# Batch-conditioned linear layer, top-1 expert routing, ReLU FFN with residual

A Trainium2 kernel in raw Bass, and a series of changes to it. Each change is traced through the code, then its result is given.

The kernel mixes a conditioned weight per batch, projects the 2048 tokens, picks one of eight experts per token by the largest gate logit, and runs a two-layer ReLU network over 23 slot tiles sorted by expert, of which at least 16 are used. Weights arrive as 32 chunks on the sync engine's DMA queue; the scalar and vector engines split each chunk into fp16 high and low halves in `wsp`, whose last twelve places first hold `x16`, `condw` and `xT`. The projected rows and the original rows go to `both_rows` in HBM, from which the GPSIMD queue gathers each slot tile into a ring of six buffers and scatters the results to `out`. The tensor engine transposes gathered rows and runs both layers with hi/lo products accumulated in PSUM banks that the scalar engine seeds with the biases. All ordering is explicit: counting semaphores between engines, and DMA semaphores raised by 16 per transfer.

## The inputs

The reference program's inputs, by name, type and shape:

~~~text
x: float32 [2, 1024, 256]
cond_8: float32 [2, 8]
L0_cond_weight: float32 [8, 256, 256]
L0_cond_mask: float32 [256, 256]
L0_cond_bias: float32 [256]
L0_ffn_gate_w: float32 [8, 256]
L0_ffn_gate_b: float32 [8]
L0_ffn_w1: float32 [8, 1024, 256]
L0_ffn_b1: float32 [8, 1024]
L0_ffn_w2: float32 [8, 256, 1024]
L0_ffn_b2: float32 [8, 256]
~~~

## The kernel

This version passes the check below.

~~~python
from contextlib import ExitStack
import concourse.bass as bass
from concourse import mybir
ALU = mybir.AluOpType
ACT = mybir.ActivationFunctionType
AX = mybir.AxisListType
F32 = mybir.dt.float32
F16 = mybir.dt.float16
BF16 = mybir.dt.bfloat16
I32 = mybir.dt.int32
P = 128
B, S, D = 2, 1024, 256
E, H, G = 8, 1024, 8
TOK = B * S
TT = TOK // P
TPB = S // P
KD = D // P
KH = H // P
SLOT_TILES = TOK // P + E - 1
ST = SLOT_TILES + 1
NT = SLOT_TILES + 3
CW = KD * D
CH = 1024
CPL = D * H // P // CH
CPE = 2 * CPL
CHUNKS = E * CPE
AHEAD = 4
LOADED = 2 * CPE
EARLY = 4
PER_TILE = 2
WSCALE = 64.0
RING = 6
HALF = KH * P // 2
SURE = TOK // P
LOOPS = (SURE - 2) // RING
AFTER = 2 + LOOPS * RING
STORES = ((0, 6), (6, 10), (10, 13), (13, 15), (15, 16))
assert EARLY == AHEAD
X16_PLACE = CHUNKS - LOADED
IN_FLIGHT = 3
WARM = 8
EP = 32
CG = P // EP
FIRST_STORES = 2
XC = S // CG
def build(nc, x_t, x_rows, cond_y, cond_w, cond_mask, cond_bias, gate_t, gate_b, w_all, b1, b2, out):
    both_rows = nc.dram_tensor("both_rows", [TOK, 2 * D], F32, kind="Internal").ap()
    with ExitStack() as ctx:
        def sb(name, shape, dt=F32):
            return ctx.enter_context(nc.sbuf_tensor(name, shape, dt))
        def sem(name):
            return ctx.enter_context(nc.semaphore(name))
        wsp = sb("wsp", [P, (CHUNKS + AHEAD) * 2 * CH], F16)
        def place32(n):
            return wsp[:, bass.ds(n * 2 * CH, 2 * CH)].bitcast(F32)
        def hi_of(n):
            return wsp[:, bass.ds(n * 2 * CH, CH)]
        def lo_of(n):
            return wsp[:, bass.ds(n * 2 * CH + CH, CH)]
        at = (CHUNKS + AHEAD - 2 * CPE) * 2 * CH
        condw = wsp[:, at:at + CPE * 2 * CH].bitcast(F32).rearrange("p (g n) -> p g n", g=G)
        at += CPE * 2 * CH
        xT = wsp[:, at:at + CPE * 2 * CH].bitcast(F32).rearrange("p (k n) -> p k n", k=KD)
        x16 = wsp[:, X16_PLACE * 2 * CH:(X16_PLACE + 4) * 2 * CH].rearrange("p (a k n) -> p a k n", a=2, k=KD)
        stage = sb("stage", [P, TT * D + 5 * CW])
        xf = stage[:, 0:TT * D].rearrange("p (t n) -> p t n", n=D)
        at = TT * D
        wbot = stage[:, at:at + 2 * CW].rearrange("p (b k n) -> p b k n", b=B, k=KD)
        oh_slot = stage[:, at:at + TT * P // 2].bitcast(F16).rearrange("p (t n) -> p t n", t=TT)
        at += 2 * CW
        w_t = stage[:, at:at + 2 * CW].bitcast(F16).rearrange("p (b a n) -> p b a n", b=B, a=2)
        at += 2 * CW
        mask = stage[:, at:at + CW]
        w1s = stage[:, 0:2 * CPL * CH].bitcast(F16).rearrange("p (b n) -> p b n", b=2)
        hT = sb("hT", [P, 2, 2, KH * P], F16)
        tables = hT[:, :, :, :].rearrange("p b a n -> p (b a n)").bitcast(F32)
        y_diag = tables[:, 0:G * P].rearrange("p (g n) -> p g n", g=G)
        taken = [0]
        def table(words):
            taken[0] += words
            assert taken[0] <= 2 * KH * P
            return tables[:, taken[0] - words:taken[0]]
        logits_t = table(B * XC)
        pick = table(TT * E).rearrange("p (t e) -> p t e", e=E)
        per_tile = table(E * TT)
        upto = table(E * TT).rearrange("p (e t) -> p e t", e=E)
        place = table(E * TT).rearrange("p (e t) -> p e t", e=E)
        sel = table(TT * ST).rearrange("p (t n) -> p t n", n=ST)
        tok_rhs = table(TT * ST // 2).bitcast(F16).rearrange("p (t n) -> p t n", n=ST)
        past = table(NT * E).rearrange("p (t e) -> p t e", e=E)
        b2_all = sb("b2_all", [P, E, D])
        y_all = sb("y_all", [P, B * G])
        gate = sb("gate", [P, KD, CG * EP])
        bias_col = sb("bias_col", [P, KD])
        gate_w = sb("gate_w", [P, B, KD * EP])
        logit_bias = sb("logit_bias", [P, 1])
        gate_bias = sb("gate_bias", [P, 1])
        b1_col = sb("b1_col", [P, E * KH])
        ident = sb("ident", [P, P])
        ones = sb("ones", [P, E * TT])
        before = sb("before", [P, P], BF16)
        ones_h = sb("ones_h", [P, P], BF16)
        iota_r = sb("iota_r", [P, P], F16)
        e_less_8 = sb("e_less_8", [P, E])
        tile_no = sb("tile_no", [P, ST])
        tile_at = sb("tile_at", [P, NT])
        usual_goal = sb("usual_goal", [P, NT])
        tok_no = sb("tok_no", [P, TT])
        best = sb("best", [P, TT])
        first = sb("first", [P, TT])
        oh = sb("oh", [P, E, TT], BF16)
        count = sb("count", [P, E])
        padded_i = sb("padded_i", [P, 2, E], I32)
        padded = sb("padded", [P, E])
        ends = sb("ends", [P, E])
        offs = sb("offs", [P, 3, E])
        slot_f = sb("slot_f", [P, TT])
        slot_i = sb("slot_i", [P, 3, TT], I32)
        slot_lo = sb("slot_lo", [P, TT])
        slot_hi = sb("slot_hi", [P, TT])
        warm = sb("warm", [P, 1])
        tok_of_slot = sb("tok_of_slot", [P, ST], I32)
        tile_e = sb("tile_e", [P, NT])
        goal_f = sb("goal_f", [P, 2, NT])
        same = sb("same", [P, NT])
        packed = sb("packed", [P, 4, ST])
        tile_expert = sb("tile_expert", [P, ST], I32)
        tile_plan = sb("tile_plan", [P, ST], I32)
        tiles_used = sb("tiles_used", [P, 2], I32)
        rows_in = sb("rows_in", [P, RING, 2 * D])
        xg, res = rows_in[:, :, 0:D], rows_in[:, :, D:2 * D]
        xs = sb("xs", [P, 2, 2, D], F16)
        psum = ctx.enter_context(nc.psum_tensor("psum", [P, 8, 512], F32))
        ps_prefix = psum[:, 0, 0:E * TT]
        ps_xT = [psum[:, 7 * n, 0:D] for n in range(2)]
        ps_wT = [psum[:, 1, :], psum[:, 2, :]]
        ps_gate = [psum[:, 3, 0:KD * EP], psum[:, 0, 0:KD * EP]]
        ps_gate_bias = psum[:, 7, 0:1]
        ps_logits_t = [psum[:, 5 + b, 0:XC] for b in range(B)]
        ps_logits = psum[:, 3, 0:TT * EP]
        ps_wbot1 = psum[:, 4, :]
        ps_count, ps_tok = psum[:, 0, E * TT:2 * E * TT], psum[:, 0, 2 * E * TT:2 * E * TT + ST]
        ps_rows = [psum[:, 4 + n, 0:D] for n in range(4)]
        ps_h = [[psum[:, 1 + 2 * n + q, :] for q in range(2)] for n in range(2)]
        ps_y = [psum[:, 5 + n, 0:D] for n in range(2)]
        ld_y, ld_mask, ld_small, ld_b1, ld_b2 = map(sem, ["ld_y", "ld_mask", "ld_small", "ld_b1", "ld_b2"])
        ld_cw = [sem(f"ld_cw{n}") for n in range(4)]
        ld_x = [sem(f"ld_x{n}") for n in range(B)]
        ld_chunk = [sem(f"ld_chunk{n}") for n in range(CPE)]
        landed = sem("landed")
        consts = sem("consts")
        pool_step = sem("pool_step")
        y_diag_ready = sem("y_diag_ready")
        wbot1_ps = sem("wbot1_ps")
        wbot0_ready = sem("wbot0_ready")
        wbot1_ready = sem("wbot1_ready")
        wT_ps = sem("wT_ps")
        wT_ready = sem("wT_ready")
        wT_lo_ready = sem("wT_lo_ready")
        x16_hi_ready = sem("x16_hi_ready")
        x16_lo_ready = [sem(f"x16_lo_ready{n}") for n in range(4)]
        primed = sem("primed")
        y_seeded = sem("y_seeded")
        h_seeded = sem("h_seeded")
        gate_ps = sem("gate_ps")
        gate_w_ready = sem("gate_w_ready")
        gate_bias_ps = sem("gate_bias_ps")
        logit_bias_ready = sem("logit_bias_ready")
        logits_t_ps = sem("logits_t_ps")
        logits_t_ready = sem("logits_t_ready")
        logits_ps = sem("logits_ps")
        rows_ps = sem("rows_ps")
        rows_ready = sem("rows_ready")
        rows_stored = [sem(f"rows_stored{n}") for n in range(len(STORES))]
        hi_ready = sem("hi_ready")
        lo_late = sem("lo_late")
        oh_ready = sem("oh_ready")
        rank_ps = sem("rank_ps")
        dve_step = sem("dve_step")
        tok_rhs_ready = sem("tok_rhs_ready")
        tok_ps = sem("tok_ps")
        experts_known = sem("experts_known")
        routed = sem("routed")
        x_in = [sem(f"x_in{n}") for n in range(RING)]
        x_stored = sem("x_stored")
        stored = [sem(f"stored{n}") for n in range(RING)]
        xT_ps = sem("xT_ps")
        xhi_ready = sem("xhi_ready")
        xlo_ready = sem("xlo_ready")
        w1_ready = sem("w1_ready")
        h_ps = sem("h_ps")
        hhi_ready = sem("hhi_ready")
        hlo_ready = sem("hlo_ready")
        y_ps = sem("y_ps")
        y_ready = sem("y_ready")
        N_CONST = 10
        RANKS_AFTER = 3
        HIGH_AFTER = (2, 6, 10)
        def quarter(q):
            return slice(q * TOK // 4, (q + 1) * TOK // 4)
        def late(i, n):
            return not isinstance(i, int) or i >= n
        class Plan:
            def __init__(self, eng, i):
                word = eng.value_load(tile_plan[0:1, bass.ds(i + 1, 1)], min_val=0, max_val=(1 << 18) - 1)
                self.expert, self.next_expert = word & 7, (word >> 3) & 7
                self.goal, self.next_goal = (word >> 6) & 31, (word >> 11) & 31
                self.same, self.next_same = (word >> 16) & 1, (word >> 17) & 1
        def following_plan(eng, i, plan):
            return None if isinstance(i, int) and i == SLOT_TILES - 1 else Plan(eng, i + 1)
        def split_chunks(eng, split, done, goal):
            more = goal - done
            with eng.If(more > 0):
                with eng.Fori(0, more) as m:
                    split(nc.s_assert_within(done + m, 0, CHUNKS - EARLY - 1, skip_runtime_bounds_check_because=
                                             "done + m < goal, which is at most CHUNKS - EARLY"))
            with eng.Else():
                eng.nop()
        def if_used(eng, used, i, work):
            if not isinstance(i, int) or i < SURE:
                work()
            elif i < SLOT_TILES:
                with eng.If(used > i):
                    work()
                with eng.Else():
                    eng.nop()
        def load_used(eng):
            return eng.value_load(tiles_used[0:1, 1:2], min_val=SURE, max_val=SLOT_TILES)
        def slot_tiles(eng, tile, plans=True):
            plan = tile(0, 0, 0, 1, plans and Plan(eng, 0))
            tile(1, 1, 1, 1, plan)
            with eng.Fori(0, LOOPS) as j:
                plan = plans and Plan(eng, RING * j + 2)
                for u in range(RING):
                    plan = tile(RING * j + 2 + u, u % 2, (2 + u) % RING, j + 1 + (2 + u) // RING, plan)
            plan = plans and Plan(eng, AFTER)
            for i in range(AFTER, SLOT_TILES):
                plan = tile(i, i % 2, i % RING, i // RING + 1, plan)
        block = ctx.enter_context(nc.Block())
        @block.sync
        def _(sp):
            sp.dma_start(y_all[:, :], cond_y.partition_broadcast(P)).then_inc(ld_y, 16)
            for n in range(4):
                sp.dma_start(condw[:, 2 * n:2 * n + 2, :], cond_w[n]).then_inc(ld_cw[n], 16)
            sp.dma_start(mask, cond_mask).then_inc(ld_mask, 16)
            for b in range(B):
                sp.dma_start(xT[:, :, b * S:(b + 1) * S], x_t[:, :, b * S:(b + 1) * S]).then_inc(ld_x[b], 16)
            def load_chunk(e, q):
                src = w_all[bass.ds(e, 1), :, q * CH:(q + 1) * CH].rearrange("o p n -> (o p) n")
                sp.dma_start(place32(e * CPE + q + AHEAD), src).then_inc(ld_chunk[q], 16)
            def confirm(q, turn):
                sp.wait_ge(ld_chunk[q], 16 * turn)
                sp.sem_inc(landed, 1)
            def store_rows(n):
                t, end = STORES[n]
                sp.wait_ge(rows_ready, end)
                sp.dma_start(both_rows[t * P:end * P, 0:D].rearrange("(t p) d -> p t d", p=P),
                             xf[:, t:end, :]).then_inc(rows_stored[n], 16)
            for q in range(CPE):
                load_chunk(0, q)
            for e in range(1, LOADED // CPE):
                for q in range(CPE):
                    confirm(q, e)
                    load_chunk(e, q)
            for n in range(len(STORES)):
                store_rows(n)
            for q in range(CPE):
                confirm(q, LOADED // CPE)
            sp.wait_ge(x_in[0], 16)
            sp.wait_ge(wbot0_ready, 1)
            sp.wait_ge(wbot1_ready, 1)
            sp.wait_ge(rows_ps, TT)
            for n in range(len(STORES)):
                sp.wait_ge(rows_stored[n], 16)
            for q in range(IN_FLIGHT):
                load_chunk(LOADED // CPE, q)
            sp.dma_start(b2_all[:, :, :], b2.partition_broadcast(P)).then_inc(ld_b2, 16)
            with sp.Fori(LOADED // CPE, E - 1) as e:
                for q in range(CPE):
                    confirm(q, e + 1)
                    load_chunk(e + (q + IN_FLIGHT) // CPE, (q + IN_FLIGHT) % CPE)
            for q in range(CPE):
                confirm(q, E)
                if q + IN_FLIGHT < CPE:
                    load_chunk(E - 1, q + IN_FLIGHT)
        @block.gpsimd
        def _(pool):
            g = nc.gpsimd
            g.memset(ident[:, :], 0.0).then_inc(pool_step, 1)
            g.memset(ones_h[:, :], 1.0).then_inc(pool_step, 1)
            pool.wait_ge(pool_step, 2)
            g.affine_select(out=ident[:, :], in_=ident[:, :], compare_op=ALU.not_equal, fill=1.0, base=0,
                            pattern=[[-1, P]], channel_multiplier=1).then_inc(consts, 1)
            g.memset(ones[:, :], 1.0).then_inc(consts, 1)
            g.affine_select(out=before[:, :], in_=ones_h[:, :], compare_op=ALU.is_gt, fill=0.0, base=0,
                            pattern=[[1, P]], channel_multiplier=-1).then_inc(consts, 1)
            def iota(t, pattern, base=0, cm=0):
                g.iota(t, pattern, base=base, channel_multiplier=cm,
                       allow_small_or_imprecise_dtypes=True).then_inc(consts, 1)
            iota(iota_r[:, :], [[1, P]])
            iota(e_less_8[:, :], [[1, E]], base=-E)
            iota(tile_no[:, :], [[1, ST]])
            iota(tile_at[:, :], [[P, NT]], base=-P)
            iota(tok_no[:, :], [[P, TT]], base=-TOK, cm=1)
            iota(usual_goal[:, :], [[PER_TILE, NT]], base=-2 * PER_TILE)
            g.memset(same[:, :], 0.0).then_inc(consts, 1)
            g.memset(rows_in[:, :, :], 0.0).then_inc(pool_step, 1)
            def token(i):
                return bass.IndirectOffsetOnAxis(ap=tok_of_slot[:, i:i + 1], axis=0)
            def gather(i):
                if i >= RING:
                    pool.wait_ge(stored[i % RING], 16 * (i // RING))
                g.indirect_dma_start(rows_in[:, i % RING, :], None, both_rows, token(i),
                                     bounds_check=TOK - 1, oob_is_err=False).then_inc(x_in[i % RING], 16)
            def scatter(i):
                pool.wait_ge(y_ready, i + 1)
                g.indirect_dma_start(out, token(i), res[:, i % RING, :], None,
                                     bounds_check=TOK - 1, oob_is_err=False).then_inc(stored[i % RING], 16)
            pool.wait_ge(pool_step, 3)
            for n in range(len(STORES)):
                pool.wait_ge(rows_stored[n], 16)
            pool.wait_ge(routed, 1)
            pool.wait_ge(x_stored, 32)
            for i in range(RING):
                gather(i)
            pool.wait_ge(experts_known, 1)
            used = load_used(pool)
            for i in range(SLOT_TILES):
                if_used(pool, used, i, lambda: scatter(i))
                if i >= 1:
                    if_used(pool, used, i + RING - 1, lambda: gather(i + RING - 1))
            for i in range(SURE - RING, SLOT_TILES):
                if_used(pool, used, i, lambda: pool.wait_ge(stored[i % RING], 16 * (i // RING + 1)))
        @block.scalar
        def _(act):
            a = nc.scalar
            act.dma_start(gate[:, :, :], gate_t).then_inc(ld_small, 16)
            act.dma_start(bias_col[:, :], cond_bias.rearrange("(k p) -> p k", p=P),
                          allow_slow_non_contiguous=True).then_inc(ld_small, 16)
            act.dma_start(b1_col[:, :], b1).then_inc(ld_b1, 16)
            act.dma_start(gate_bias[:, :], gate_b).then_inc(ld_small, 16)
            act.wait_ge(consts, 1)
            a.copy(warm[:, :], ident[:, 0:1])
            act.wait_ge(ld_y, 16)
            for n in range(G):
                a.mul(y_diag[:, n, :], ident[:, :], y_all[:, G + n:G + n + 1]).then_inc(y_diag_ready, 1)
            def x_high(q):
                act.wait_ge(ld_x[q // 2], 16)
                part = quarter(q)
                a.copy(x16[:, 0, :, part], xT[:, :, part]).then_inc(x16_hi_ready, 1)
            def w_t_out(b):
                act.wait_ge(wT_ps, b + 1)
                a.mul(w_t[:, b, 0, :], ps_wT[b], WSCALE).then_inc(wT_ready, 1)
            def high(n):
                act.wait_ge(landed, n + 1)
                a.mul(hi_of(n), place32(n + AHEAD), WSCALE).then_inc(hi_ready, 1)
            act.wait_ge(ld_small, 48)
            act.wait_ge(gate_bias_ps, 1)
            a.activation(logit_bias[:, :], ps_gate_bias, ACT.Identity, bias=gate_bias[:, 0:1]).then_inc(logit_bias_ready, 1)
            def x_store(h):
                part = slice(h * TOK // 2, (h + 1) * TOK // 2)
                act.dma_start(both_rows[part, D:2 * D].rearrange("(t p) d -> p t d", p=P),
                              x_rows[part, :].rearrange("(t p) d -> p t d", p=P)).then_inc(x_stored, 16)
            for q in range(4):
                x_high(q)
            x_store(0)
            high(0)
            w_t_out(0)
            w_t_out(1)
            x_store(1)
            for t in range(TT):
                act.wait_ge(rows_ps, t + 1)
                a.mul(xf[:, t, :], ps_rows[t % 4], 1.0 / WSCALE).then_inc(rows_ready, 1)
                if t in HIGH_AFTER:
                    high(1 + HIGH_AFTER.index(t))
            def high_late(m):
                act.wait_ge(landed, m + EARLY + 1)
                act.wait_ge(lo_late, m + 1)
                a.mul(hi_of(m + EARLY), place32(m + EARLY + AHEAD), WSCALE).then_inc(hi_ready, 1)
            act.wait_ge(experts_known, 1)
            def x_hi(i, b):
                act.wait_ge(xT_ps, i + 1)
                if late(i, 2):
                    act.wait_ge(h_ps, 2 * i - 2)
                for k in range(KD):
                    last = a.activation(xs[:, b, 0, k * P:(k + 1) * P], ps_xT[b][:, k * P:(k + 1) * P], ACT.Identity,
                                        bias=bias_col[:, k:k + 1])
                last.then_inc(xhi_ready, 1)
            def seed_h(i, b, e):
                if late(i, 2):
                    act.wait_ge(hlo_ready, 2 * i - 2)
                a.mul(psum[:, 1 + 2 * b:3 + 2 * b, :].rearrange("p q (c n) -> p (q c) n", n=P),
                      b1_col[:, bass.ds(e * KH, KH)].unsqueeze(2).to_broadcast([P, KH, P]), WSCALE).then_inc(h_seeded, 1)
            def seed_y(i, b, e):
                if late(i, 2):
                    act.wait_ge(y_ready, i - 1)
                a.mul(ps_y[b], b2_all[:, bass.ds(e, 1), :].rearrange("p a n -> p (a n)"),
                      WSCALE * WSCALE).then_inc(y_seeded, 1)
            def h_hi(i, b):
                if late(i, 2):
                    act.wait_ge(y_ps, i - 1)
                for q in range(2):
                    act.wait_ge(h_ps, 2 * i + q + 1)
                    a.activation(hT[:, b, 0, q * HALF:(q + 1) * HALF], ps_h[b][q], ACT.Relu).then_inc(hhi_ready, 1)
            used = load_used(act)
            plan = Plan(act, -1)
            act.wait_ge(ld_b1, 16)
            act.wait_ge(primed, 1)
            x_hi(0, 0)
            seed_h(0, 0, plan.next_expert)
            split_chunks(act, high_late, 0, plan.goal)
            split_chunks(act, high_late, plan.goal, plan.next_goal)
            def tile(i, b, r, turn, plan):
                if_used(act, used, i + 1, lambda: x_hi(i + 1, 1 - b))
                if_used(act, used, i + 2, lambda: split_chunks(act, high_late, plan.goal, plan.next_goal))
                next_plan = following_plan(act, i, plan)
                if_used(act, used, i + 1, lambda: seed_h(i + 1, 1 - b, plan.next_expert))
                if_used(act, used, i, lambda: h_hi(i, b))
                if not late(i, 1):
                    act.wait_ge(ld_b2, 16)
                if_used(act, used, i, lambda: seed_y(i, b, plan.expert))
                return next_plan
            slot_tiles(act, tile)
        @block.vector
        def _(dve):
            v = nc.vector
            step = [0]
            def then(ins):
                ins.then_inc(dve_step, 1)
                step[0] += 1
                dve.wait_ge(dve_step, step[0])
            dve.wait_ge(ld_y, 16)
            acc = wbot[:, 0, :, :].rearrange("p k n -> p (k n)")
            for n in range(G):
                if n % 2 == 0:
                    dve.wait_ge(ld_cw[n // 2], 16)
                if n == 0:
                    then(v.tensor_scalar(acc, condw[:, 0, :], y_all[:, 0:1], None, ALU.mult))
                else:
                    then(v.scalar_tensor_tensor(acc, condw[:, n, :], y_all[:, n:n + 1], acc, ALU.mult, ALU.add))
            dve.wait_ge(ld_mask, 16)
            v.tensor_tensor(acc, acc, mask, ALU.mult).then_inc(wbot0_ready, 1)
            dve.wait_ge(wbot1_ps, 1)
            v.tensor_tensor(wbot[:, 1, :, :].rearrange("p k n -> p (k n)"), ps_wbot1, mask, ALU.mult).then_inc(wbot1_ready, 1)
            def logits_t_out(b):
                dve.wait_ge(logits_t_ps, b + 1)
                v.tensor_scalar(logits_t[:, b * XC:(b + 1) * XC], ps_logits_t[b], logit_bias[:, 0:1], None,
                                ALU.add).then_inc(logits_t_ready, 1)
            def x_low(q):
                dve.wait_ge(x16_hi_ready, q + 1)
                part = quarter(q)
                v.tensor_tensor(x16[:, 1, :, part], xT[:, :, part], x16[:, 0, :, part],
                                ALU.subtract).then_inc(x16_lo_ready[q], 1)
            def w_t_low(b):
                dve.wait_ge(wT_ready, b + 1)
                v.scalar_tensor_tensor(w_t[:, b, 1, :], ps_wT[b], WSCALE, w_t[:, b, 0, :],
                                       ALU.mult, ALU.subtract).then_inc(wT_lo_ready, 1)
            def gate_w_out(b):
                dve.wait_ge(gate_ps, b + 1)
                v.tensor_copy(gate_w[:, b, :], ps_gate[b]).then_inc(gate_w_ready, 1)
            gate_w_out(0)
            gate_w_out(1)
            x_low(0)
            x_low(1)
            dve.wait_ge(logit_bias_ready, 1)
            logits_t_out(0)
            x_low(2)
            logits_t_out(1)
            x_low(3)
            w_t_low(0)
            def low(n):
                dve.wait_ge(hi_ready, n + 1)
                v.scalar_tensor_tensor(lo_of(n), place32(n + AHEAD), WSCALE, hi_of(n),
                                       ALU.mult, ALU.subtract).then_inc(lo_late, 1)
            def low_late(m):
                dve.wait_ge(hi_ready, m + EARLY + 1)
                v.scalar_tensor_tensor(lo_of(m + EARLY), place32(m + EARLY + AHEAD), WSCALE, hi_of(m + EARLY),
                                       ALU.mult, ALU.subtract).then_inc(lo_late, 1)
            def over_e(t):
                return t.unsqueeze(2).to_broadcast([P, TT, E])
            e_bc = e_less_8[:, :].unsqueeze(1).to_broadcast([P, TT, E])
            dve.wait_ge(logits_ps, 1)
            logits = ps_logits.rearrange("p (t e) -> p t e", e=EP)[:, :, 0:E]
            dve.wait_ge(consts, N_CONST)
            then(v.tensor_reduce(best[:, :], logits, AX.X, ALU.max))
            then(v.tensor_tensor(pick[:, :, :], logits, over_e(best[:, :]), ALU.is_equal))
            then(v.tensor_tensor(pick[:, :, :], pick[:, :, :], e_bc, ALU.mult))
            then(v.tensor_reduce(first[:, :], pick[:, :, :], AX.X, ALU.min))
            v.tensor_tensor(oh[:, :, :].rearrange("p e t -> p t e"), e_bc, over_e(first[:, :]),
                            ALU.is_equal).then_inc(oh_ready, 1)
            w_t_low(1)
            dve.wait_ge(rank_ps, 1)
            then(v.tensor_copy(per_tile[:, :], ps_count))
            v.tensor_reduce(count[:, :], per_tile[:, :].rearrange("p (e t) -> p e t", e=E), AX.X, ALU.add)
            upto_f = upto[:, :, :].rearrange("p e t -> p (e t)")
            then(v.tensor_tensor_scan(upto_f, ones[:, 0:E * TT], per_tile[:, :], 0.0, ALU.mult, ALU.add))
            then(v.tensor_scalar(padded_i[:, 0, :], count[:, :], float(P - 1), None, ALU.add))
            then(v.tensor_scalar(padded_i[:, 1, :], padded_i[:, 0, :], -P, None, ALU.bitwise_and))
            then(v.tensor_copy(padded[:, :], padded_i[:, 1, :]))
            v.tensor_tensor(offs[:, 1, :], upto[:, :, TT - 1], count[:, :], ALU.subtract)
            then(v.tensor_tensor_scan(ends[:, :], ones[:, 0:E], padded[:, :], 0.0, ALU.mult, ALU.add))
            then(v.tensor_tensor(offs[:, 0, :], ends[:, :], padded[:, :], ALU.subtract))
            then(v.tensor_tensor(offs[:, 2, :], offs[:, 0, :], offs[:, 1, :], ALU.subtract))
            place_f = place[:, :, :].rearrange("p e t -> p (e t)")
            then(v.tensor_tensor(place_f, upto_f, per_tile[:, :], ALU.subtract))
            then(v.tensor_tensor(place_f, ps_prefix, place_f, ALU.add))
            then(v.tensor_tensor(place[:, :, :], place[:, :, :], offs[:, 2, :].unsqueeze(2).to_broadcast([P, E, TT]), ALU.add))
            then(v.tensor_tensor(place[:, :, :], place[:, :, :], oh[:, :, :], ALU.mult))
            then(v.tensor_reduce(slot_f[:, :], place[:, :, :].rearrange("p e t -> p t e"), AX.X, ALU.add))
            then(v.tensor_copy(slot_i[:, 0, :], slot_f[:, :]))
            v.tensor_scalar(slot_i[:, 1, :], slot_i[:, 0, :], P - 1, None, ALU.bitwise_and)
            then(v.tensor_scalar(slot_i[:, 2, :], slot_i[:, 0, :], 7, None, ALU.logical_shift_right))
            v.tensor_copy(slot_lo[:, :], slot_i[:, 1, :])
            then(v.tensor_copy(slot_hi[:, :], slot_i[:, 2, :]))
            then(v.tensor_tensor(sel[:, :, :], tile_no[:, :].unsqueeze(1).to_broadcast([P, TT, ST]),
                                 slot_hi[:, :].unsqueeze(2).to_broadcast([P, TT, ST]), ALU.is_equal))
            v.tensor_tensor(tok_rhs[:, :, :], sel[:, :, :], tok_no[:, :].unsqueeze(2).to_broadcast([P, TT, ST]),
                            ALU.mult).then_inc(tok_rhs_ready, 1)
            for t in range(TT):
                v.tensor_scalar(oh_slot[:, t, :], iota_r[:, :], slot_lo[:, t:t + 1], None, ALU.is_equal).then_inc(tok_rhs_ready, 1)
            low(0)
            low(1)
            dve.wait_ge(tok_ps, 1)
            v.tensor_scalar(tok_of_slot[:, :], ps_tok, float(TOK), None, ALU.add).then_inc(routed, 1)
            then(v.tensor_tensor(past[:, :, :], ends[:, :].unsqueeze(1).to_broadcast([P, NT, E]),
                                 tile_at[:, :].unsqueeze(2).to_broadcast([P, NT, E]), ALU.is_le))
            then(v.tensor_reduce(tile_e[:, :], past[:, :, :], AX.X, ALU.add))
            then(v.tensor_scalar(tile_e[:, :], tile_e[:, :], float(E - 1), None, ALU.min))
            v.tensor_copy(tile_expert[:, :], tile_e[:, 1:1 + ST])
            then(v.tensor_scalar(goal_f[:, 0, :], tile_e[:, :], float(CPE), float(CPE - EARLY), ALU.mult, ALU.add))
            then(v.tensor_tensor(goal_f[:, 0, :], goal_f[:, 0, :], usual_goal[:, :], ALU.max))
            then(v.tensor_scalar(goal_f[:, 1, :], goal_f[:, 0, :], float(CHUNKS - EARLY), 0.0, ALU.min, ALU.max))
            v.tensor_tensor(same[:, 2:NT], tile_e[:, 2:NT], tile_e[:, 0:NT - 2], ALU.is_equal)
            then(v.tensor_scalar(tiles_used[:, 0:1], ends[:, E - 1:E], 1.0, None, ALU.mult))
            v.tensor_scalar(tiles_used[:, 1:2], tiles_used[:, 0:1], 7, None, ALU.logical_shift_right)
            v.scalar_tensor_tensor(packed[:, 0, :], tile_e[:, 1:1 + ST], 8.0, tile_e[:, 0:ST], ALU.mult, ALU.add)
            then(v.scalar_tensor_tensor(packed[:, 1, :], goal_f[:, 1, 2:2 + ST], 32.0, goal_f[:, 1, 1:1 + ST], ALU.mult, ALU.add))
            v.scalar_tensor_tensor(packed[:, 2, :], packed[:, 1, :], 64.0, packed[:, 0, :], ALU.mult, ALU.add)
            then(v.scalar_tensor_tensor(packed[:, 3, :], same[:, 1:1 + ST], 2.0, same[:, 0:ST], ALU.mult, ALU.add))
            then(v.scalar_tensor_tensor(tile_plan[:, :], packed[:, 3, :], 65536.0, packed[:, 2, :], ALU.mult, ALU.add))
            v.nop().then_inc(experts_known, 1)
            dve.wait_ge(experts_known, 1)
            dve.wait_ge(tok_ps, 1)
            def w1_into(b, expert):
                v.tensor_copy(w1s[:, b, :], wsp[:, bass.ds(expert * (CPE * 2 * CH), CPL * 2 * CH)]).then_inc(w1_ready, 1)
            def w1_copy(i, b, plan):
                dve.wait_ge(lo_late, plan.goal + AHEAD)
                if late(i, 2):
                    dve.wait_ge(h_ps, 2 * i - 2)
                    with dve.If(plan.next_same == 0):
                        w1_into(b, plan.next_expert)
                    with dve.Else():
                        dve.wait_ge(w1_ready, i)
                        dve.nop().then_inc(w1_ready, 1)
                else:
                    w1_into(b, plan.next_expert)
            def x_lo(i, b):
                dve.wait_ge(xhi_ready, i + 1)
                for k in range(KD):
                    last = v.scalar_tensor_tensor(xs[:, b, 1, k * P:(k + 1) * P], ps_xT[b][:, k * P:(k + 1) * P],
                                                  bias_col[:, k:k + 1], xs[:, b, 0, k * P:(k + 1) * P],
                                                  ALU.add, ALU.subtract)
                last.then_inc(xlo_ready, 1)
            def h_lo(i, b):
                for q in range(2):
                    dve.wait_ge(hhi_ready, 2 * i + q + 1)
                    v.scalar_tensor_tensor(hT[:, b, 1, q * HALF:(q + 1) * HALF], ps_h[b][q], 0.0,
                                           hT[:, b, 0, q * HALF:(q + 1) * HALF], ALU.max, ALU.subtract).then_inc(hlo_ready, 1)
            def y_out(i, b, r):
                dve.wait_ge(y_ps, i + 1)
                v.scalar_tensor_tensor(res[:, r, :], ps_y[b], 1.0 / (WSCALE * WSCALE), res[:, r, :],
                                       ALU.mult, ALU.add).then_inc(y_ready, 1)
            used = load_used(dve)
            plan = Plan(dve, -1)
            for n in range(FIRST_STORES):
                dve.wait_ge(rows_stored[n], 16)
            dve.wait_ge(lo_late, CPL)
            with dve.If(plan.next_expert == 0):
                w1_into(0, 0)
            with dve.Else():
                dve.nop()
            low(2)
            low(3)
            x_lo(0, 0)
            for n in range(FIRST_STORES, len(STORES)):
                dve.wait_ge(rows_stored[n], 16)
            split_chunks(dve, low_late, 0, plan.goal)
            with dve.If(plan.next_expert > 0):
                w1_copy(0, 0, plan)
            with dve.Else():
                dve.nop()
            split_chunks(dve, low_late, plan.goal, plan.next_goal)
            def tile(i, b, r, turn, plan):
                if_used(dve, used, i + 1, lambda: w1_copy(i + 1, 1 - b, plan))
                if_used(dve, used, i + 1, lambda: x_lo(i + 1, 1 - b))
                if late(i, 2):
                    if_used(dve, used, i - 2, lambda: y_out(i - 2, b, (r - 2) % RING))
                if_used(dve, used, i + 2, lambda: split_chunks(dve, low_late, plan.goal, plan.next_goal))
                next_plan = following_plan(dve, i, plan)
                if_used(dve, used, i, lambda: h_lo(i, b))
                return next_plan
            slot_tiles(dve, tile)
            for i in (SLOT_TILES - 2, SLOT_TILES - 1):
                if_used(dve, used, i, lambda: y_out(i, i % 2, i % RING))
        @block.tensor
        def _(pe):
            t_ = nc.tensor
            def turn_w(b):
                pe.wait_ge([wbot0_ready, wbot1_ready][b], 1)
                for kt in range(KD):
                    for ko in range(KD):
                        last = t_.transpose(ps_wT[b][:, kt * D + ko * P:kt * D + ko * P + P],
                                            wbot[:, b, ko, kt * P:kt * P + P], ident[:, :])
                last.then_inc(wT_ps, 1)
            def fold_gate(b):
                for kt in range(KD):
                    for ko in range(KD):
                        last = t_.matmul(ps_gate[b][:, kt * EP:(kt + 1) * EP], wbot[:, b, ko, kt * P:kt * P + P],
                                         gate[:, ko, 0:EP], start=(ko == 0), stop=(ko == KD - 1))
                last.then_inc(gate_ps, 1)
            def rows(t):
                b = t // TPB
                if t % TPB == 0:
                    pe.wait_ge(wT_ready, b + 1)
                    pe.wait_ge(wT_lo_ready, b + 1)
                if t % (TT // 4) == 0:
                    pe.wait_ge(x16_lo_ready[t // (TT // 4)], 1)
                if t >= 4:
                    pe.wait_ge(rows_ready, t - 3)
                for k in range(KD):
                    for xp, wp in ((0, 0), (0, 1), (1, 0)):
                        last = t_.matmul(ps_rows[t % 4], x16[:, xp, k, t * P:(t + 1) * P],
                                         w_t[:, b, wp, k * D:(k + 1) * D], start=(k + xp + wp == 0),
                                         stop=(k == KD - 1 and xp == 1))
                last.then_inc(rows_ps, 1)
            def gate_logits(b):
                pe.wait_ge(ld_x[b], 16)
                pe.wait_ge(gate_w_ready, b + 1)
                tokens = xT[:, :, b * S:(b + 1) * S].rearrange("p k (h j n) -> p k j h n", j=CG, n=P)
                for k in range(KD):
                    for j in range(CG):
                        last = t_.matmul(ps_logits_t[b][j * EP:(j + 1) * EP, :], gate_w[:, b, k * EP:(k + 1) * EP],
                                         tokens[:, k, j, :, :], start=(k == 0), stop=(k == KD - 1))
                last.then_inc(logits_t_ps, 1)
            def turn_logits(b):
                pe.wait_ge(logits_t_ready, b + 1)
                for h in range(XC // P):
                    n = b * XC + h * P
                    last = t_.transpose(ps_logits[:, n:n + P], logits_t[:, n:n + P], ident[:, :])
                return last
            def keep_clock_up(n):
                for _ in range(n):
                    t_.matmul(psum[:, 6, :], ones_h[:, :], ones_h[:, :].unsqueeze(1).to_broadcast([P, 4, P]),
                              start=True, stop=True)
            pe.wait_ge(consts, 2)
            keep_clock_up(WARM)
            for n in range(G):
                pe.wait_ge(y_diag_ready, n + 1)
                if n % 2 == 0:
                    pe.wait_ge(ld_cw[n // 2], 16)
                last = t_.matmul(ps_wbot1, y_diag[:, n, :], condw[:, n, :], start=(n == 0), stop=(n == G - 1))
            last.then_inc(wbot1_ps, 1)
            pe.wait_ge(ld_small, 48)
            for ko in range(KD):
                last = t_.matmul(ps_gate_bias, gate[:, ko, :], bias_col[:, ko:ko + 1], start=(ko == 0), stop=(ko == KD - 1))
            last.then_inc(gate_bias_ps, 1)
            pe.wait_ge(wbot0_ready, 1)
            fold_gate(0)
            pe.wait_ge(wbot1_ready, 1)
            fold_gate(1)
            gate_logits(0)
            gate_logits(1)
            turn_w(0)
            turn_logits(0)
            turn_logits(1).then_inc(logits_ps, 1)
            turn_w(1)
            for t in range(RANKS_AFTER):
                rows(t)
            pe.wait_ge(oh_ready, 1)
            pe.wait_ge(consts, N_CONST)
            oh_f = oh[:, :, :].rearrange("p e t -> p (e t)")
            t_.matmul(ps_prefix, before[:, :], oh_f, start=True, stop=True)
            t_.matmul(ps_count, ones_h[:, :], oh_f, start=True, stop=True).then_inc(rank_ps, 1)
            for t in range(RANKS_AFTER, TT):
                rows(t)
            for t in range(TT):
                pe.wait_ge(tok_rhs_ready, t + 2)
                last = t_.matmul(ps_tok, oh_slot[:, t, :], tok_rhs[:, t, :], start=(t == 0), stop=(t == TT - 1))
            last.then_inc(tok_ps, 1)
            pe.wait_ge(rows_ready, TT)
            for bank in range(1, 7):
                last = t_.matmul(psum[:, bank, :], ones_h[:, :], ones_h[:, :].unsqueeze(1).to_broadcast([P, 4, P]),
                                 start=True, stop=True)
            last.then_inc(primed, 1)
            pe.wait_ge(routed, 1)
            keep_clock_up(14)
            pe.wait_ge(experts_known, 1)
            def turn_x(i, b, r, turn):
                pe.wait_ge(x_in[r], 16 * turn)
                if late(i, 2):
                    pe.wait_ge(xlo_ready, i - 1)
                for k in range(KD):
                    last = t_.transpose(ps_xT[b][:, k * P:(k + 1) * P], xg[:, r, k * P:(k + 1) * P], ident[:, :])
                last.then_inc(xT_ps, 1)
            def layer1(i, b):
                pe.wait_ge(w1_ready, i + 1)
                pe.wait_ge(xlo_ready, i + 1)
                pe.wait_ge(h_seeded, i + 1)
                for c in range(KH):
                    o = ps_h[b][c // 4][:, (c % 4) * P:(c % 4 + 1) * P]
                    for k in range(KD):
                        for wp, xp in ((0, 0), (0, 1), (1, 0)):
                            w = k * 2 * CH + wp * CH + c * P
                            last = t_.matmul(o, w1s[:, b, w:w + P], xs[:, b, xp, k * P:(k + 1) * P],
                                             start=False, stop=(c % 4 == 3 and k == KD - 1 and wp == 1),
                                             skip_group_check=True)
                    if c % 4 == 3:
                        last.then_inc(h_ps, 1)
            def layer2(i, b):
                e = pe.value_load(tile_expert[0:1, bass.ds(i, 1)], min_val=0, max_val=E - 1)
                pe.wait_ge(y_seeded, i + 1)
                for c in range(KH):
                    if c % 4 == 0:
                        pe.wait_ge(hlo_ready, 2 * i + c // 4 + 1)
                    chunk = CPL + c * D // CH
                    high = wsp[:, bass.ds(e * (CPE * 2 * CH) + chunk * 2 * CH + c * D % CH, D)]
                    low = wsp[:, bass.ds(e * (CPE * 2 * CH) + chunk * 2 * CH + CH + c * D % CH, D)]
                    for hp, w in ((0, high), (1, high), (0, low)):
                        last = t_.matmul(ps_y[b], hT[:, b, hp, c * P:(c + 1) * P], w,
                                         start=False, stop=(c == KH - 1 and w is low), skip_group_check=True)
                last.then_inc(y_ps, 1)
            used = load_used(pe)
            turn_x(0, 0, 0, 1)
            def tile(i, b, r, turn, plan=None):
                if_used(pe, used, i + 1, lambda: turn_x(i + 1, 1 - b, (r + 1) % RING, turn + (1 if r == RING - 1 else 0)))
                if_used(pe, used, i, lambda: layer1(i, b))
                if late(i, 1):
                    if_used(pe, used, i - 1, lambda: layer2(i - 1, 1 - b))
            slot_tiles(pe, tile, plans=False)
            i = SLOT_TILES - 1
            if_used(pe, used, i, lambda: layer2(i, i % 2))
def kernel(x, cond_8, L0_cond_weight, L0_cond_mask, L0_cond_bias, L0_ffn_gate_w, L0_ffn_gate_b,
           L0_ffn_w1, L0_ffn_b1, L0_ffn_w2, L0_ffn_b2):
    import numpy as np
    import concourse.bacc as bacc
    from concourse.bass_utils import run_bass_kernel_spmd
    def c(a):
        return np.ascontiguousarray(a)
    def padded_gate(a):
        return np.tile(np.pad(a, ((0, 0), (0, EP - E))), (1, CG))
    x, y, cw, cm, cb, gw, gb, w1, b1, w2, b2 = map(np.asarray, (
        x, cond_8, L0_cond_weight, L0_cond_mask, L0_cond_bias, L0_ffn_gate_w, L0_ffn_gate_b,
        L0_ffn_w1, L0_ffn_b1, L0_ffn_w2, L0_ffn_b2))
    rows = x.reshape(TOK, D)
    w1_l = w1.transpose(0, 2, 1).reshape(E, KD, P, H).transpose(0, 2, 1, 3).reshape(E, P, D * H // P)
    w2_l = w2.transpose(0, 2, 1).reshape(E, KH, P, D).transpose(0, 2, 1, 3).reshape(E, P, D * H // P)
    arrays = {
        "x_t": c(rows.T.reshape(KD, P, TOK).transpose(1, 0, 2)),
        "x_rows": c(rows),
        "cond_y": c(y.reshape(B * G)),
        "cond_w": c(cw.reshape(4, 2, KD, P, D).transpose(0, 3, 1, 2, 4).reshape(4, P, 2, CW)),
        "cond_mask": c(cm.reshape(KD, P, D).transpose(1, 0, 2).reshape(P, CW)),
        "cond_bias": c(cb),
        "gate_t": padded_gate(gw.T).reshape(KD, P, CG * EP).transpose(1, 0, 2).copy(),
        "gate_b": padded_gate(gb[None, :]).reshape(P, 1),
        "w_all": c(np.concatenate([w1_l, w2_l], axis=2)),
        "b1": c(b1.reshape(E * KH, P).T),
        "b2": c(b2),
    }
    nc = bacc.Bacc("TRN2", target_bir_lowering=False, num_devices=1)
    args = [nc.dram_tensor(n, a.shape, mybir.dt.from_np(a.dtype), kind="ExternalInput").ap() for n, a in arrays.items()]
    out = nc.dram_tensor("out", (TOK, D), F32, kind="ExternalOutput").ap()
    build(nc, *args, out)
    r = run_bass_kernel_spmd(nc, [arrays], core_ids=[0])
    return r.results[0]["out"].reshape(B, S, D)
~~~

## The check

Each version is built for the chip and then run in the instruction-level simulator with its race detector on. The run must end, and the outputs must be finite and agree with the reference within bounds. A version can fail by a data race (a PSUM bank conflict among them), a semaphore race, a deadlock, NaN or inf, wrong values, a read of memory that it has not written, or a refusal by the build. The simulator fills memory that was never written with NaN and refuses most reads of bytes that still belong to an earlier tile.

## Change 1, to the kernel above

~~~diff
--- before.py
+++ after.py
@@ -272,17 +272,15 @@
             sp.wait_ge(rows_ps, TT)
             for n in range(len(STORES)):
                 sp.wait_ge(rows_stored[n], 16)
-            for q in range(IN_FLIGHT):
+            for q in range(CPE):
                 load_chunk(LOADED // CPE, q)
             sp.dma_start(b2_all[:, :, :], b2.partition_broadcast(P)).then_inc(ld_b2, 16)
-            with sp.Fori(LOADED // CPE, E - 1) as e:
+            with sp.Fori(LOADED // CPE + 1, E) as e:
+                for q in range(CPE):
+                    load_chunk(e, q)
+            with sp.Fori(LOADED // CPE, E) as e:
                 for q in range(CPE):
                     confirm(q, e + 1)
-                    load_chunk(e + (q + IN_FLIGHT) // CPE, (q + IN_FLIGHT) % CPE)
-            for q in range(CPE):
-                confirm(q, E)
-                if q + IN_FLIGHT < CPE:
-                    load_chunk(E - 1, q + IN_FLIGHT)
         @block.gpsimd
         def _(pool):
             g = nc.gpsimd
~~~

The change issues all remaining chunk loads first and confirms them in a second loop, keeping the CPE semaphores of ld_chunk. Two things are to be checked: whether ld_chunk[q] at 16 * (e + 1) proves that chunk q of expert e has fully landed, and whether each place32 destination is past its last use as x16, condw or xT when its load is issued.

Each `load_chunk(e, q)` writes 128 partitions, so 16 DMA engines share it, and each adds 1 to `ld_chunk[q]` when its own eight partitions have landed. When the late loads begin, experts 0 and 1 are confirmed and every `ld_chunk[q]` stands at 32. SP then issues experts 2 to 7, six loads per semaphore, with no `confirm` among them.

`confirm(0, 3)` waits for 48, which is 16 more increments from any of those six loads. The Trainium skill's page "DMA: Bandwidth & Descriptors" states that with two DMAs in flight on one semaphore, early completions of the later one can fill the earlier one's count. Fifteen from expert 2 and one from expert 3 make 48 while a share of chunk 8 is missing. `landed` becomes 9, and `high_late(4)` scales stale words of `place32(12)`.

The destinations are places 12 to 35. `wbot0_ready`, `wbot1_ready` and `rows_ps` at 16 still stand ahead of the loads and follow the last uses of `condw`, `x16` and `xT`. The count on the shared semaphore is what breaks.

Verdict: it fails with a semaphore race.

Result: the version failed with a semaphore race.

~~~text
SemaphoreRace: SP (I-195) waits for semaphore $111 ld_chunk0 >= 48, which can be met by SP (I-103) (incremented it to 48) and also by SP (I-131) (incremented it to 128): on hardware the wait may pass after either.
~~~

## Change 2, to the kernel above

~~~diff
--- before.py
+++ after.py
@@ -488,12 +488,12 @@
             then(v.tensor_reduce(first[:, :], pick[:, :, :], AX.X, ALU.min))
             v.tensor_tensor(oh[:, :, :].rearrange("p e t -> p t e"), e_bc, over_e(first[:, :]),
                             ALU.is_equal).then_inc(oh_ready, 1)
+            x_low(2)
             w_t_low(1)
             dve.wait_ge(rank_ps, 1)
-            then(v.tensor_copy(per_tile[:, :], ps_count))
-            v.tensor_reduce(count[:, :], per_tile[:, :].rearrange("p (e t) -> p e t", e=E), AX.X, ALU.add)
+            v.tensor_reduce(count[:, :], ps_count.rearrange("p (e t) -> p e t", e=E), AX.X, ALU.add)
             upto_f = upto[:, :, :].rearrange("p e t -> p (e t)")
-            then(v.tensor_tensor_scan(upto_f, ones[:, 0:E * TT], per_tile[:, :], 0.0, ALU.mult, ALU.add))
+            then(v.tensor_tensor_scan(upto_f, ones[:, 0:E * TT], ps_count, 0.0, ALU.mult, ALU.add))
             then(v.tensor_scalar(padded_i[:, 0, :], count[:, :], float(P - 1), None, ALU.add))
             then(v.tensor_scalar(padded_i[:, 1, :], padded_i[:, 0, :], -P, None, ALU.bitwise_and))
             then(v.tensor_copy(padded[:, :], padded_i[:, 1, :]))
@@ -501,8 +501,9 @@
             then(v.tensor_tensor_scan(ends[:, :], ones[:, 0:E], padded[:, :], 0.0, ALU.mult, ALU.add))
             then(v.tensor_tensor(offs[:, 0, :], ends[:, :], padded[:, :], ALU.subtract))
             then(v.tensor_tensor(offs[:, 2, :], offs[:, 0, :], offs[:, 1, :], ALU.subtract))
+            x_low(3)
             place_f = place[:, :, :].rearrange("p e t -> p (e t)")
-            then(v.tensor_tensor(place_f, upto_f, per_tile[:, :], ALU.subtract))
+            then(v.tensor_tensor(place_f, upto_f, ps_count, ALU.subtract))
             then(v.tensor_tensor(place_f, ps_prefix, place_f, ALU.add))
             then(v.tensor_tensor(place[:, :, :], place[:, :, :], offs[:, 2, :].unsqueeze(2).to_broadcast([P, E, TT]), ALU.add))
             then(v.tensor_tensor(place[:, :, :], place[:, :, :], oh[:, :, :], ALU.mult))
@@ -518,8 +519,6 @@
                             ALU.mult).then_inc(tok_rhs_ready, 1)
             for t in range(TT):
                 v.tensor_scalar(oh_slot[:, t, :], iota_r[:, :], slot_lo[:, t:t + 1], None, ALU.is_equal).then_inc(tok_rhs_ready, 1)
-            low(0)
-            low(1)
             dve.wait_ge(tok_ps, 1)
             v.tensor_scalar(tok_of_slot[:, :], ps_tok, float(TOK), None, ALU.add).then_inc(routed, 1)
             then(v.tensor_tensor(past[:, :, :], ends[:, :].unsqueeze(1).to_broadcast([P, NT, E]),
~~~

The change makes the vector engine read ps_count in place of per_tile, inserts x_low(2) and x_low(3) calls in the routing code, and drops the low(0) and low(1) calls there. Two things are to be checked: whether x16[:, 1] is final in each quarter before rows reads it, and whether lo_late can reach CPL at the wait before w1_into(0, 0).

The earlier `x_low(2)` and `x_low(3)` calls remain, so each now runs twice and raises its `x16_lo_ready[q]` to 2. `rows` waits for 1, which the first call meets. For quarter 2 the second call sits ahead of `w_t_low(1)`, and `rows(8)` waits for `wT_lo_ready` at 2, so that rewrite is ordered. For quarter 3 the second call follows the `offs[:, 2, :]` step, after `w_t_low(1)`. Of the vector engine `rows(12)` waits only for `x16_lo_ready[3]` at 1, and it reads `x16[:, 1]` while that call may be writing it. The rewrite stores the same bytes, since `xT` and `x16[:, 0]` are unchanged; the access is still unordered, which the check refuses.

`lo_late` is raised only by `low` and `low_late`. With `low(0)` and `low(1)` gone it is 0 at `dve.wait_ge(lo_late, CPL)`, which needs 2, and `low(2)` comes later on that same queue: a deadlock on a chip too. The vector engine first passes `dve.wait_ge(tok_ps, 1)`, which follows every `rows` call, so the race is met first.

Verdict: it fails with a data race.

Result: the version failed with a data race.

~~~text
RaceCondition: Single-core race (core 0)
READ(wsp) without proper synchronization with prior op WRITE(wsp) which is DVE instruction #36, but this READ is only synchronized with DVE instructions through #26.
Prior Instruction I-2575 : DVE TensorTensor wait:S[x16_hi_ready]>=4 out=[dt.float16@wsp_set+54784:[[73728, 128], [2048, 2], [1, 512]]] in=[dt.float32@wsp_set+34304:[[36864, 128], [2048, 2], [1, 512]], dt.float16@wsp_set+50688:[[73728, 128], [2048, 2], [1, 512]]] op=AluOpType.subtract  update:S[x16_lo_ready3]++1
Current Instruction I-4832 :  PE Matmult out=[dt.float32@psum_set+2048:[[4096, 128], [1, 256]]] in=[dt.float16@stage_set+11264:[[13312, 128], [1, 256]], dt.float16@wsp_set+54784:[[73728, 128], [1, 128]]] start_tensor_calc=False stop_tensor_calc=False tile_size=(128, 128) tile_position=(0, 0) 
~~~

## Change 3, to the kernel above

~~~diff
--- before.py
+++ after.py
@@ -242,7 +242,8 @@
             sp.dma_start(y_all[:, :], cond_y.partition_broadcast(P)).then_inc(ld_y, 16)
             for n in range(4):
                 sp.dma_start(condw[:, 2 * n:2 * n + 2, :], cond_w[n]).then_inc(ld_cw[n], 16)
-            sp.dma_start(mask, cond_mask).then_inc(ld_mask, 16)
+                if n == 0:
+                    sp.dma_start(mask, cond_mask).then_inc(ld_mask, 16)
             for b in range(B):
                 sp.dma_start(xT[:, :, b * S:(b + 1) * S], x_t[:, :, b * S:(b + 1) * S]).then_inc(ld_x[b], 16)
             def load_chunk(e, q):
@@ -266,23 +267,23 @@
                 store_rows(n)
             for q in range(CPE):
                 confirm(q, LOADED // CPE)
-            sp.wait_ge(x_in[0], 16)
+            sp.wait_ge(x_in[1], 16)
             sp.wait_ge(wbot0_ready, 1)
             sp.wait_ge(wbot1_ready, 1)
             sp.wait_ge(rows_ps, TT)
             for n in range(len(STORES)):
                 sp.wait_ge(rows_stored[n], 16)
-            for q in range(IN_FLIGHT):
-                load_chunk(LOADED // CPE, q)
+            load_chunk(LOADED // CPE, 0)
+            load_chunk(LOADED // CPE, 1)
             sp.dma_start(b2_all[:, :, :], b2.partition_broadcast(P)).then_inc(ld_b2, 16)
             with sp.Fori(LOADED // CPE, E - 1) as e:
                 for q in range(CPE):
                     confirm(q, e + 1)
-                    load_chunk(e + (q + IN_FLIGHT) // CPE, (q + IN_FLIGHT) % CPE)
+                    load_chunk(e + (q + 2) // CPE, (q + 2) % CPE)
             for q in range(CPE):
                 confirm(q, E)
-                if q + IN_FLIGHT < CPE:
-                    load_chunk(E - 1, q + IN_FLIGHT)
+                if q + 2 < CPE:
+                    load_chunk(E - 1, q + 2)
         @block.gpsimd
         def _(pool):
             g = nc.gpsimd
~~~

The change moves the mask load up, waits on x_in[1] instead of x_in[0] before the later chunk loads, and keeps two chunks in flight instead of three. Two things are to be checked: whether the offset of 2 loads every chunk once with at most one unconfirmed load per ld_chunk[q], and whether the waits before those loads cover every use of the bytes they overwrite.

The two opening loads are chunks 8 and 9. In `sp.Fori(LOADED // CPE, E - 1)`, experts 2 to 6, the step that confirms chunk c loads chunk c + 2, which gives 10 to 29. The tail confirms 28 and 29, loading 30 and 31, then confirms those. Each chunk is loaded once. While chunk c of these is awaited, at most c and c + 1 are unconfirmed, on different `ld_chunk[q]`, and expert e's load is number e + 1 on its semaphore, so it alone completes 16 * (e + 1).

These loads fill places 12 to 35 of `wsp`; `x16`, `condw` and `xT` lie in 24 to 35. `wbot0_ready` and `wbot1_ready` follow the vector and tensor engines' `condw` reads. `rows_ps` at 16 follows the last `x16` read, with `gate_logits` and all of `x_low` before it, so `xT` is done. `x_in[1]` is not needed to guard these bytes; `gather(1)` needs `routed`, `rows_stored` and `x_stored`, and no chunk beyond 7, so that wait ends. The mask keeps `ld_mask` and its own columns of `stage`.

Verdict: it passes the check.

Result: the version passed the check.

## Change 4, to the kernel above

~~~diff
--- before.py
+++ after.py
@@ -643,7 +643,6 @@
                                          tokens[:, k, j, :, :], start=(k == 0), stop=(k == KD - 1))
                 last.then_inc(logits_t_ps, 1)
             def turn_logits(b):
-                pe.wait_ge(logits_t_ready, b + 1)
                 for h in range(XC // P):
                     n = b * XC + h * P
                     last = t_.transpose(ps_logits[:, n:n + P], logits_t[:, n:n + P], ident[:, :])
@@ -671,6 +670,7 @@
             gate_logits(0)
             gate_logits(1)
             turn_w(0)
+            pe.wait_ge(logits_t_ready, 2)
             turn_logits(0)
             turn_logits(1).then_inc(logits_ps, 1)
             turn_w(1)
@@ -686,7 +686,11 @@
             for t in range(TT):
                 pe.wait_ge(tok_rhs_ready, t + 2)
                 last = t_.matmul(ps_tok, oh_slot[:, t, :], tok_rhs[:, t, :], start=(t == 0), stop=(t == TT - 1))
-            last.then_inc(tok_ps, 1)
+                if t == TT - 1:
+                    last.then_inc(tok_ps, 1)
+                else:
+                    t_.matmul(psum[:, 3, 0:D], ones_h[:, :], ones_h[:, :].unsqueeze(1).to_broadcast([P, 2, P]),
+                              start=True, stop=True)
             pe.wait_ge(rows_ready, TT)
             for bank in range(1, 7):
                 last = t_.matmul(psum[:, bank, :], ones_h[:, :], ones_h[:, :].unsqueeze(1).to_broadcast([P, 4, P]),
~~~

The change replaces the two logits_t_ready waits in turn_logits with one wait for 2 after turn_w(0), and puts filler matmuls into bank 3 between the ps_tok matmuls. Two things are to be checked: whether logits_t_ready can reach 2 while the tensor engine stands at that wait, and whether bank 3 holds nothing still needed, and ps_tok keeps its partial sums, when the fillers run.

When the tensor engine reaches `pe.wait_ge(logits_t_ready, 2)`, `gate_logits(0)` and `gate_logits(1)` are already issued, so `logits_t_ps` will reach 2. `logits_t_out(1)` also needs `logit_bias_ready` and, through `x_low(2)`, `x16_hi_ready` at 3. The scalar engine supplies both before its first wait on `wT_ps`, and `w_t_low(0)` stands behind `logits_t_out(1)`. The two increments arrive without anything queued after the wait, and both halves of `logits_t` are written before either transpose reads them.

Bank 3 has held `ps_gate[0]` and `ps_logits`. The vector engine's last read of it is the `pick` comparison, which `then` completes well before `tok_rhs` is written. Every filler follows `pe.wait_ge(tok_rhs_ready, t + 2)`, so no reader remains; `ps_h[1][0]` is seeded there only after `primed`. `ps_tok` is in bank 0. The Trainium skill's page "PSUM — Partial Sum Buffer" limits what a group's first matmul clears to the bank it writes, so a filler with `start=True` leaves the bits of `ps_tok` set and its sixteen products add up. `tok_ps` is still raised by the last of them.

Verdict: it passes the check.

Result: the version passed the check.
